# A change to a kernel

A Trainium2 kernel in raw Bass. Each change is traced through the code before it is run; then its result is given, and at the end why.

## The inputs

The reference program's inputs, by name, type and shape:

~~~text
x: float32 [32, 128, 128]
ctx_1024: float32 [32, 128, 128]
g_xattn: float32 [4]
g_ffn: float32 [4]
L0_xattn_Wq: float32 [128, 1024]
L0_xattn_bq: float32 [1024]
L0_xattn_Wk: float32 [128, 1024]
L0_xattn_bk: float32 [1024]
L0_xattn_Wv: float32 [128, 1024]
L0_xattn_bv: float32 [1024]
L0_xattn_Wo: float32 [1024, 128]
L0_xattn_bo: float32 [128]
L0_ffn_gate_w: float32 [8, 128]
L0_ffn_w1: float32 [8, 128, 128]
L0_ffn_b1: float32 [8, 128]
L0_ffn_w2: float32 [8, 128, 128]
L0_ffn_b2: float32 [8, 128]
L0_ffn_w3: float32 [8, 128, 128]
L0_ffn_b3: float32 [8, 128]
L0_ffn_sw1: float32 [256, 128]
L0_ffn_sw2: float32 [256, 128]
L0_ffn_sw3: float32 [128, 256]
L1_xattn_igate_kernel: float32 [384, 4]
L1_xattn_igate_bias: float32 [4]
L1_xattn_fgate_kernel: float32 [384, 4]
L1_xattn_fgate_bias: float32 [4]
L1_xattn_rms_scale: float32 [32]
L1_ffn_gate_w: float32 [8, 128]
L1_ffn_lb_bias: float32 [8]
L1_ffn_expert_gate_w: float32 [8, 64, 128]
L1_ffn_expert_up_w: float32 [8, 64, 128]
L1_ffn_expert_down_w: float32 [8, 128, 64]
L1_ffn_shared_gate_w: float32 [128, 128]
L1_ffn_shared_up_w: float32 [128, 128]
L1_ffn_shared_down_w: float32 [128, 128]
L2_xattn_ln_m_g: float32 [128]
L2_xattn_ln_m_b: float32 [128]
L2_xattn_ln_l_g: float32 [128]
L2_xattn_ln_l_b: float32 [128]
L2_xattn_Wq: float32 [128, 1024]
L2_xattn_Wkv: float32 [128, 2048]
L2_xattn_Wout: float32 [1024, 128]
L2_ffn_router_w: float32 [8, 128]
L2_ffn_router_b: float32 [8]
L2_ffn_fc1_w: float32 [8, 512, 128]
L2_ffn_fc1_b: float32 [8, 512]
L2_ffn_fc2_w: float32 [8, 128, 512]
L2_ffn_fc2_b: float32 [8, 128]
L2_ffn_layer_scale: float32 [8, 128]
L3_xattn_Wq: float32 [128, 128]
L3_xattn_Wk: float32 [128, 128]
L3_ffn_ln1_weight: float32 [128]
L3_ffn_ln1_bias: float32 [128]
L3_ffn_ln2_weight: float32 [128]
L3_ffn_ln2_bias: float32 [128]
L3_ffn_qkv_weight: float32 [192, 128]
L3_ffn_proj_weight: float32 [128, 128]
L3_ffn_router_weight: float32 [128, 8]
L3_ffn_moe_w1: float32 [8, 128, 256]
L3_ffn_moe_w2: float32 [8, 256, 128]
~~~

## The kernel

This version passes the check below. Parts that the changes do not touch are left out, as marked.

~~~python
from contextlib import ExitStack
import numpy as np
import concourse.bass as bass
from concourse import mybir
F32 = mybir.dt.float32
BF16 = mybir.dt.bfloat16
ALU = mybir.AluOpType
ACT = mybir.ActivationFunctionType
AX = mybir.AxisListType
ds = bass.ds
P = 128
NB = 32
# ... lines 13 to 16 left out
BANK = 512
LN_EPS = 1e-5
class Chain:
    def __init__(self, eng, sem, base=0):
        self.eng, self.sem, self.base, self.n = eng, sem, base, 0
# ... lines 22 to 27 left out
def wait_apart(eng, sem):
    eng.sem_inc(sem, 1)
def per_row(ap, n):
    return ap.unsqueeze(2).to_broadcast([ap.shape[0], ap.shape[1], n])
# ... lines 32 to 46 left out
    def sb(self, name, shape, dt=F32):
        return self.ctx.enter_context(self.nc.sbuf_tensor(f"{self.name}_{name}", shape, dt))
    def ps(self, name, shape, dt=F32):
        return self.ctx.enter_context(self.nc.psum_tensor(f"{self.name}_{name}_ps", shape, dt))
    def sem(self, name):
        sem = self.sem_ctx.enter_context(self.nc.semaphore(f"{self.name}_{name}"))
        if self.sem_ctx is not self.ctx:
            self.stage.sems.append(sem)
        return sem
# ... lines 56 to 63 left out
        for sem in last:
# ... lines 65 to 76 left out
    def wait(self, eng):
        eng.wait_ge(self.arrived, 16 * len(self.loads))
class KeysAhead:
# ... lines 80 to 92 left out
    def take(self, act, i):
# ... lines 94 to 97 left out
        act.activation(self.kept[i % n][:, :], self.banks[i % len(self.banks)][:, :], ACT.Copy).then_inc(self.taken, 1)
# ... lines 99 to 254 left out
def normalise(nc, k, name, source="x", twice=False, gain=None, shift=None, gate_w=None, logits=None, arriving=None,
              fetch=(), gains=None, attended=None):
    with ExitStack() as ctx:
# ... lines 258 to 283 left out
        with nc.Block() as block:
# ... lines 285 to 383 left out
            def _(act):
# ... lines 385 to 402 left out
                def take(g):
                    act.wait_ge(turned, g + 1)
                    place = k.cols[:, g * BANK:(g + 1) * BANK]
                    if gain is None:
                        act.activation(place, turned_ps[g % BANKS][:, :], ACT.Copy).then_inc(evacuated, 1)
# ... lines 408 to 441 left out
def normalise_measured(nc, k, name, twice=False, gain=None, shift=None, keep_rows=False, gate_w=None, columns=None,
# ... lines 443 to 447 left out
    with ExitStack() as ctx:
# ... lines 449 to 464 left out
        with nc.Block() as block:
# ... lines 466 to 532 left out
            def _(act):
# ... lines 534 to 543 left out
                def take(g):
# ... lines 545 to 551 left out
                    if gain is None:
                        act.activation(place, turned_cols, ACT.Copy).then_inc(evacuated, 1)
# ... lines 554 to 567 left out
def l0_attention(nc, k):
    H, DK = 16, 64
    C = H * DK // P
    SC = 1.0 / DK ** 0.5
    BODY, LAST_LAG = 2, 2
    LOOPS = (NB - 1 - LAST_LAG) // BODY
    with ExitStack() as ctx:
# ... lines 575 to 580 left out
        v = [s.sb(f"v{i}", [P, H, DK]) for i in two]
        probs = [s.sb(f"probs{i}", [P, H, P]) for i in two]
# ... lines 583 to 585 left out
        nm = s.sb("nm", [P, H])
        sums, inv = ([s.sb(f"{n}{i}", [P, H]) for i in two] for n in ("sums", "inv"))
# ... lines 588 to 591 left out
        (s_mm, v_mm, q_mm, k_mm, av_mm, y_mm, nm_ready, probs_done, v_out, q_ready,
         k_ready, inv_ready, v_ready, o_ready, x_done, bo_added, bq_ready, bo_ready) = (s.sem(n) for n in (
             "s_mm", "v_mm", "q_mm", "k_mm", "av_mm", "y_mm", "nm_ready",
             "probs_done", "v_out", "q_ready", "k_ready", "inv_ready", "v_ready", "o_ready", "x_done", "bo_added",
# ... lines 596 to 599 left out
        def wait(eng, sem, q, per_tile, value):
            n = q * (BODY * per_tile) + value
            if not isinstance(q, int) or n >= 1:
                eng.wait_ge(sem, n)
        def schedule(eng, steps):
            def run(q, c):
                for step, behind in steps:
                    if not isinstance(q, int) or 0 <= q * BODY + c - behind < NB:
                        step(q, c - behind)
            for c in range(-1, LAST_LAG):
                run(0, c)
            with eng.Fori(0, LOOPS) as q:
                for c in range(LAST_LAG, LAST_LAG + BODY):
                    run(q, c)
            for c in range(LAST_LAG, NB + LAST_LAG - LOOPS * BODY):
                run(LOOPS, c)
        def tile(q, c):
            return (q * BODY + c) % NB
        with nc.Block() as block:
            zero_last_stage(block, k)
            @block.sync
            def _(sp):
# ... lines 622 to 625 left out
                schedule(sp, [(load, -1)])
            @block.tensor
            def _(pe):
# ... lines 629 to 649 left out
                def scores(q, c):
                    wait(pe, q_ready, q, 2, 2 * (c + 1))
                    wait(pe, k_ready, q, 2, 2 * (c + 1))
                    wait(pe, probs_done, q, H, H * c)
# ... lines 654 to 660 left out
                def apply(half):
                    def run(q, c):
                        if half == 0:
                            wait(pe, probs_done, q, H, H * (c + 1))
                            wait(pe, v_ready, q, 1, c + 1)
                        if half == 0:
                            wait(pe, x_done, q, 1, c)
                        else:
                            wait(pe, o_ready, q, 2, 2 * c)
# ... lines 670 to 676 left out
                def output(q, c):
                    wait(pe, o_ready, q, 2, 2 * (c + 1))
# ... lines 679 to 682 left out
                schedule(pe, [(scores, 0), (values, 0), (apply(0), 1), (apply(1), 1), (queries, -1), (keys, -1),
                              (output, 1)])
            @block.scalar
            def _(act):
                w.wait(act)
                def exps(half):
# ... lines 689 to 696 left out
                def take_output(half):
                    def run(q, c):
                        wait(act, av_mm, q, 2, 2 * c + half + 1)
                        act.activation(oT[:, 4 * half:4 * half + 4, :],
                                       av_ps[half][:, :].rearrange("p (c n) -> p c n", c=4), ACT.Copy).then_inc(o_ready, 1)
# ... lines 702 to 709 left out
                schedule(act, [(exps(0), 0), (take_output(0), 1), (exps(1), 0), (take_output(1), 1), (take_keys, -1)])
            @block.gpsimd
            def _(pool):
# ... lines 713 to 718 left out
                def scale_values(q, c):
                    wait(pool, v_out, q, 2, 2 * (c + 1))
                    wait(pool, inv_ready, q, 1, c + 1)
                    pool.tensor_tensor(v[c % 2][:, :, :], v[c % 2][:, :, :], per_row(inv[c % 2][:, :], DK), ALU.mult
                                       ).then_inc(v_ready, 1)
                schedule(pool, [(add_bias, 0), (scale_values, 0)])
            @block.vector
            def _(dve):
# ... lines 727 to 745 left out
                def take_queries(q, c):
                    for half in two:
                        wait(dve, q_mm, q, 2, 2 * c + half + 1)
                        dve.scalar_tensor_tensor(out=qT[:, 4 * half:4 * half + 4, :],
                                                 in0=proj[half][:, :].rearrange("p (c n) -> p c n", c=4), scalar=SC,
                                                 in1=per_row(bq_scaled[:, 4 * half:4 * half + 4], P),
                                                 op0=ALU.mult, op1=ALU.add).then_inc(q_ready, 1)
                def invert(q, c):
                    wait(dve, probs_done, q, H, H * (c + 1))
                    wait(dve, v_ready, q, 1, c - 1)
                    dve.reciprocal(inv[c % 2][:, :], sums[c % 2][:, :]).then_inc(inv_ready, 1)
                def add_output(q, c):
# ... lines 758 to 760 left out
                    dve.scalar_tensor_tensor(out=xt, in0=av_ps[0][:, 0:D], scalar=k.tg[:, 0:1], in1=xt,
                                             op0=ALU.mult, op1=ALU.add).then_inc(x_done, 1)
                def measure(q, c):
                    wait(dve, x_done, q, 1, c + 1)
                    dve.bn_stats(k.stats[:, ds(tile(q, c), 1), :].rearrange("p o s -> p (o s)"),
                                 k.x[:, ds(tile(q, c), 1), :].rearrange("p o d -> p (o d)")).then_inc(k.measured, 1)
                schedule(dve, [(maxima(0), 0), (add_output, 2), (take_values(0), 0), (maxima(1), 0), (take_values(1), 0),
                               (take_queries, -1), (invert, 0), (measure, 2)])
def top_two(link, dve, k, p, rest, eq, first, best, sel):
    for i, src in enumerate((p, rest)):
        link(dve.tensor_reduce(best[i][:, :], src[:, :, :], AX.X, ALU.max))
        link(dve.tensor_tensor(eq[:, :, :], src[:, :, :], per_row(best[i][:, :], E), ALU.is_equal))
        link(dve.tensor_tensor(eq[:, :, :], eq[:, :, :], per_group(k.rank[:, :], NB), ALU.mult))
        link(dve.tensor_reduce(first[:, :], eq[:, :, :], AX.X, ALU.max))
        link(dve.tensor_tensor(sel[i][:, :, :], eq[:, :, :], per_row(first[:, :], E), ALU.is_equal))
# ... lines 776 to 778 left out
def l0_mixture(nc, k):
# ... lines 780 to 783 left out
    AHEAD = 4
    with ExitStack() as ctx:
# ... lines 786 to 822 left out
        with nc.Block() as block:
# ... lines 824 to 973 left out
            def _(act):
# ... lines 975 to 977 left out
                def sum_ahead(g):
                    act.wait_ge(x2_mm, g + 1)
                    act.activation(acc[g][:, :], x2_ps[g % 2][:, :], ACT.Copy).then_inc(ahead_summed, 1)
                for g in range(AHEAD):
                    for c in range(SH):
# ... lines 983 to 990 left out
                        act.activation(x3[c][:, :], x3_ps[n % 2][:, :], ACT.Copy).then_inc(x3_kept, 1)
# ... lines 992 to 1018 left out
            def _(dve):
                link = Chain(dve, chain)
                link(dve.tensor_reduce(red[:, :], k.logits[:, :, :], AX.X, ALU.max))
                dve.tensor_tensor(p[:, :, :], k.logits[:, :, :], per_row(red[:, :], E), ALU.subtract).then_inc(shifted, 1)
# ... lines 1023 to 1025 left out
                link(dve.tensor_tensor(p[:, :, :], p[:, :, :], per_row(red[:, :], E), ALU.mult))
# ... lines 1027 to 1090 left out
def l1_gates(nc, k):
    NH = 4
# ... lines 1093 to 1235 left out
def l1_attention(nc, k):
    NH, HD = 4, 32
    SC = HD ** -0.5
    PAIRS = NB // 2
    with ExitStack() as ctx:
# ... lines 1241 to 1250 left out
        den, inv, ss, rs = ([s.sb(f"{n}{i}", [P, 2 * NH]) for i in two] for n in ("den", "inv", "ss", "rs"))
        hid, sq, scaled = ([s.sb(f"{n}{i}", [P, 2 * NH, HD]) for i in two] for n in ("hid", "sq", "scaled"))
        s_ps = s.ps("s", [P, NH, BANK])
        o_ps = [s.ps(f"o{i}", [P, BANK]) for i in two]
# ... lines 1255 to 1261 left out
        (w_in, filled, made, scale_made, v_ready, m_masked, s_mm, av_mm, d_ready, c_ready, den_step, hid_ready, sq_ready,
         summed, var_ready, rs_ready, weighed, scaled_ready, x_done) = (s.sem(n) for n in (
             "w_in", "filled", "made", "scale_made", "v_ready", "m_masked", "s_mm", "av_mm", "d_ready", "c_ready", "den_step",
             "hid_ready", "sq_ready", "summed", "var_ready", "rs_ready", "weighed", "scaled_ready", "x_done"))
# ... lines 1266 to 1276 left out
        with nc.Block() as block:
# ... lines 1278 to 1340 left out
            def _(pe):
# ... lines 1342 to 1350 left out
                def apply(n):
# ... lines 1352 to 1357 left out
                    for h in range(NH):
                        at = (j * NH + h) * (HD + 1)
                        ins = pe.matmul(o_ps[b % 2][:, at:at + HD + 1], c[n % 2][:, h, :], v_all[:, n, h, :],
# ... lines 1361 to 1386 left out
            def _(act):
                def take_ahead(job):
                    act.wait_ge(kv_mm, job + 1)
                    wait_slot(act, job)
                    act.activation(kept[job % SLOTS][:, :], kv_ps[job % 2][:, :], ACT.Copy).then_inc(act_kept, 1)
# ... lines 1392 to 1409 left out
            def _(dve):
# ... lines 1411 to 1423 left out
                def sums(b):
                    o = o_ps[b % 2][:, 0:2 * NH * (HD + 1)].rearrange("p (h d) -> p h d", h=2 * NH)
# ... lines 1426 to 1431 left out
                    dve.reciprocal(inv[i][:, :], den[i][:, :]).then_inc(den_step, 1)
# ... lines 1433 to 1435 left out
                    dve.tensor_tensor(hid[i][:, :, :], o[:, :, 0:HD], per_row(inv[i][:, :], HD), ALU.mult
# ... lines 1437 to 1445 left out
                def add(b):
# ... lines 1447 to 1449 left out
                    dve.tensor_tensor(scaled[i][:, :, :], scaled[i][:, :, :], per_row(rs[i][:, :], HD), ALU.mult
# ... lines 1451 to 1453 left out
                    dve.tensor_tensor(xt, xt, scaled[i][:, :, :], ALU.add).then_inc(x_done, 1)
                def measure(b):
                    dve.wait_ge(x_done, b + 1)
# ... lines 1457 to 1476 left out
def l1_mixture(nc, k):
    PAIRS, NC, RING = E // 2, E // 2 + 1, 4
    FIRST_KEYS, LATER_KEYS = 14, 3
    with ExitStack() as ctx:
# ... lines 1481 to 1511 left out
        with nc.Block() as block:
# ... lines 1513 to 1627 left out
            def _(act):
# ... lines 1629 to 1637 left out
                for g in range(NG):
                    act.wait_ge(mask_turned, g + 1)
                    act.activation(mask_rows[:, g * BANK:(g + 1) * BANK], y_ps[g % 2][0:E, :], ACT.Copy).then_inc(mask_taken, 1)
# ... lines 1641 to 1656 left out
            def _(dve):
# ... lines 1658 to 1668 left out
                link(dve.tensor_tensor(p[:, :, :], p[:, :, :], per_row(red[:, :], E), ALU.mult))
# ... lines 1670 to 1727 left out
def l2_attention(nc, k):
    H, DK, KV = 16, 64, 2 * P
    H8, Q4 = 8, 4
    SC = DK ** -0.5
    ROUNDS = NB * H // H8
    BODY, FIRST, LAST_LAG = 2, 4, 2
    LOOPS = (ROUNDS - 1 - FIRST) // BODY
    TILE = 1 / BODY
    two = range(2)
    with ExitStack() as ctx:
# ... lines 1738 to 1748 left out
        nm, sums, inv = ([[s.sb(f"{n}{i}{a}", [P, 2, 2]) for a in two] for i in two] for n in ("nm", "sums", "inv"))
# ... lines 1750 to 1752 left out
        (k_mm, q_mm, p_mm, v_mm, y_mm, s_mm, av_mm, k_ready, q_ready, p0_ready, p1_ready, v_ready, x_done,
         nm_ready, probs_done, inv_ready, scaled, t_ready, o_ready) = (s.sem(n) for n in (
             "k_mm", "q_mm", "p_mm", "v_mm", "y_mm", "s_mm", "av_mm", "k_ready", "q_ready", "p0_ready", "p1_ready",
             "v_ready", "x_done", "nm_ready", "probs_done", "inv_ready", "scaled", "t_ready", "o_ready"))
        def wait(eng, sem, q, per_round, value, most=None):
            n = q * int(BODY * per_round) + value
            if isinstance(q, int) and most is not None:
                n = min(n, most)
            if not isinstance(q, int) or n >= 1:
                eng.wait_ge(sem, n)
        def schedule(eng, steps):
            def run(q, c):
                for step, behind in steps:
                    if not isinstance(q, int) or 0 <= q * BODY + c - behind < ROUNDS:
                        step(q, c - behind)
            for c in range(-2, FIRST):
                run(0, c)
            with eng.Fori(0, LOOPS) as q:
                for c in range(FIRST, FIRST + BODY):
                    run(q, c)
            for c in range(FIRST, ROUNDS + LAST_LAG - LOOPS * BODY):
                run(LOOPS, c)
# ... lines 1775 to 1782 left out
        with nc.Block() as block:
            zero_last_stage(block, k)
            @block.sync
            def _(sp):
# ... lines 1787 to 1795 left out
                schedule(sp, [(load_keys, -2), (load_values, 0)])
            @block.gpsimd
            def _(pool):
                def scale(q, c, a):
                    wait(pool, inv_ready, q, 2, 2 * c + a + 1)
                    p = probs[c % 2][a]
                    pool.tensor_tensor(p[:, :, :], p[:, :, :],
                                       per_row(inv[c % 2][a][:, :, :].rearrange("p i o -> p (i o)"), KV), ALU.mult
# ... lines 1804 to 1808 left out
                schedule(pool, [(place_tile, 1), (part(scale, 0), 0), (part(scale, 1), 0)])
            @block.tensor
            def _(pe):
# ... lines 1812 to 1825 left out
                def apply(q, c):
# ... lines 1827 to 1830 left out
                    wait(pe, o_ready, q, 1, c)
# ... lines 1832 to 1839 left out
                def keys(q, c, a):
                    if a == 0:
                        wait(pe, x_done, q, 1, c - 3)
# ... lines 1843 to 1856 left out
                def turn_probs(q, c, a):
                    wait(pe, scaled, q, 2, 2 * c + a + 1)
                    for j in two:
                        if a == 1:
                            wait(pe, p1_ready if j else p0_ready, q, 2, 2 * c + 1)
                        elif last(q, c):
                            wait(pe, p1_ready if j else x_done, q, 1 + j, 2 * c if j else c - 1)
# ... lines 1864 to 1883 left out
                def output(q, c):
                    wait(pe, o_ready, q, 1, c + 1)
                    wait(pe, p0_ready, q, 2, 2 * (c + 2), most=2 * ROUNDS)
                    if isinstance(q, int) and q * BODY + c == ROUNDS - 1:
                        wait(pe, x_done, q, 1, c)
# ... lines 1889 to 1892 left out
                schedule(pe, [(scores, 0), (apply, 2), (part(keys, 0), -1), (queries, -1), (part(keys, 1), -1),
# ... lines 1894 to 1896 left out
            def _(act):
                def exps(a, odd):
# ... lines 1899 to 1906 left out
                def take_keys(q, c, a):
                    wait(act, k_mm, q, 2, 2 * c + a + 1)
                    wait(act, s_mm, q, 4, 4 * (c - 2) + 2 * (a + 1))
                    act.activation(kT[c % 2][:, 1, 2 * a:2 * a + 2, :], side[2 * a][:, 0:2 * P].rearrange("p (i s) -> p i s", i=2),
                                   ACT.Copy).then_inc(k_ready, 1)
                def take_p(q, c, a):
                    wait(act, p_mm, q, 4, 4 * c + 2 * a + 1)
                    wait(act, av_mm, q, 1, c)
                    act.activation(pT[a][0][:, :, :], side[0][:, :].rearrange("p (h s) -> p h s", h=Q4), ACT.Copy
                                   ).then_inc(p0_ready, 1)
                def take_output(q, c):
                    wait(act, av_mm, q, 1, c + 1)
                    wait(act, y_mm, q, 1, c)
                    act.activation(oT[:, :, :], av_ps[:, :].rearrange("p (i s) -> p i s", i=4), ACT.Copy
                                   ).then_inc(o_ready, 1)
                schedule(act, [(exps(0, 0), 0), (exps(0, 1), 0), (take_output, 2), (part(take_keys, 0), -1), (exps(1, 0), 0),
                               (part(take_keys, 1), -1), (part(take_p, 0), 1), (exps(1, 1), 0), (part(take_p, 1), 1)])
            @block.vector
            def _(dve):
# ... lines 1926 to 1937 left out
                def take_p(q, c, a):
# ... lines 1939 to 1947 left out
                def invert(q, c, a):
                    wait(dve, probs_done, q, H8, H8 * c + 4 * (a + 1))
                    dve.reciprocal(inv[c % 2][a][:, :, :], sums[c % 2][a][:, :, :]).then_inc(inv_ready, 1)
                def add_output(q, c):
                    wait(dve, y_mm, q, 1, c + 1)
                    wait(dve, x_done, q, 1, c)
                    xt = k.x[:, ds(tile(q, c), 1), :].rearrange("p o d -> p (o d)")
                    dve.scalar_tensor_tensor(out=xt, in0=side[0][:, 0:D], scalar=k.tg[:, 2:3], in1=xt,
                                             op0=ALU.mult, op1=ALU.add).then_inc(x_done, 1)
                def measure(q, c):
                    if c % 2:
                        wait(dve, x_done, q, 1, c + 1)
                        dve.bn_stats(k.stats[:, ds(tile(q, c), 1), :].rearrange("p o s -> p (o s)"),
                                     k.x[:, ds(tile(q, c), 1), :].rearrange("p o d -> p (o d)")).then_inc(k.measured, 1)
                schedule(dve, [(maxima, 0), (take_queries, -1), (part(invert, 0), 0), (part(take_p, 0), 1),
                               (part(take_values, 0), 1), (part(take_p, 1), 1), (part(take_values, 1), 1),
                               (part(invert, 1), 0), (add_output, 2), (measure, 2)])
def last_mixture(nc, k, name, gate, capacity, w):
    with ExitStack() as ctx:
        s = Space(nc, ctx, name, k)
        w1, w2 = w.w1, w.w2
        CH, OB = 2, 4
# ... lines 1970 to 1978 left out
        o_ps = [s.ps(f"o{i}", [P, BANK]) for i in range(OB)]
# ... lines 1980 to 1984 left out
        with nc.Block() as block:
# ... lines 1986 to 2002 left out
            def _(pe):
# ... lines 2004 to 2011 left out
                def output(g, u):
# ... lines 2013 to 2015 left out
                    for j in range(G4):
                        for i in range(CH):
                            ins = pe.matmul(o_ps[u % OB][:, j * D:(j + 1) * D], hidden[u % 2][:, i, j * P:(j + 1) * P],
# ... lines 2019 to 2056 left out
            def _(dve):
                link = Chain(dve, chain)
                link(dve.tensor_reduce(red[:, :], k.logits[:, :, :], AX.X, ALU.max))
                dve.tensor_tensor(p[:, :, :], k.logits[:, :, :], per_row(red[:, :], E), ALU.subtract).then_inc(shifted, 1)
# ... lines 2061 to 2063 left out
                link(dve.tensor_tensor(p[:, :, :], p[:, :, :], per_row(red[:, :], E), ALU.mult))
# ... lines 2065 to 2070 left out
                for i in range(2):
                    link(dve.tensor_tensor(eq[:, :, :] if i else rest[:, :, :], sel[i][:, :, :], per_row(best[i][:, :], E),
# ... lines 2073 to 2092 left out
                def add(g, u):
# ... lines 2094 to 2100 left out
                    for j in range(G4):
                        xt = k.x[:, ds(g * G4 + j, 1), :].rearrange("p o d -> p (o d)")
                        dve.scalar_tensor_tensor(out=xt, in0=o_ps[u % OB][:, j * D:(j + 1) * D],
# ... lines 2104 to 2110 left out
def l3_attention(nc, k):
    H, DA, ROUNDS = 16, 8, 4
    Q4, NQ = 4, 4
    SC = DA ** -0.5
    BODY = 4
    LAST_LAG = 3
    AHEAD = 4
    FIRST = BODY
    LOOPS = (NB - AHEAD - FIRST) // BODY
# ... lines 2120 to 2125 left out
    with ExitStack() as ctx:
# ... lines 2127 to 2132 left out
        WV = 32
        v = [s.sb(f"v{i}", [P, H, WV]) for i in range(4)]
        oT = s.sb("oT", [P, BANK])
        qT, kT = s.sb("qT", [P, P]), [s.sb(f"kT{i}", [P, Q4, P]) for i in two]
        score = [s.sb(f"score{i}", [P, H, P]) for i in range(4)]
        work = s.sb("work", [P, H, P])
        top = [s.sb(f"top{i}", [P, ROUNDS, H, 8]) for i in two]
        nm = [s.sb(f"nm{i}", [P, H]) for i in two]
        probs = [s.sb(f"probs{i}", [P, H, P]) for i in two]
# ... lines 2142 to 2148 stand in the diff
        base = k.l1f_w.w_down[:, 0:GT, :]
        w_stage, w_sum = [s.sb(f"l2w_stage{i}", [P, GT, E]) for i in two], s.sb("l2w_sum", [P, NB])
        wT = s.sb("l2wT", [E, WIDE])
        bias_out = s.sb("l2bias_out", [P, GT, D])
        stats = s.sb("stats", [P, GT, 6])
        dif, both, spread, mean, rstd, shift = (s.sb(n, [P, GT]) for n in (
# ... lines 2155 to 2168 left out
        place = spare(score[2], 0, E, LQ)
        capacity = int(1.2 * (NB * P // E + 1))
        ov_ps, p_ps, o2_ps, misc_ps = (s.ps(n, [P, BANK]) for n in ("o", "p", "l2o", "misc"))
        s_ps = [s.ps(f"s{i}", [P, BANK]) for i in two]
        h_ps = [s.ps(f"l2h{i}", [P, BANK]) for i in two]
# ... lines 2174 to 2180 stand in the diff
             "filled", "v_ready", "q_mm", "q_ready", "s_mm", "s_ready", "found", "nm_ready",
             "probs_done", "compared", "masked", "p_mm", "p_ready", "av_mm", "inv_ready", "o_ready", "x_done"))
        (chain, carry_made, shifted, exped, queue_ready, counted, routed) = (s.sem(n) for n in (
            "chain", "carry_made", "shifted", "exped", "queue_ready", "counted", "routed"))
        (summed, h_mm, act_done, o_mm, y_ready, x_added, w_staged, wT_mm, wT_ready, bias_mm, bias_ready,
         base_step, measured, norm_step, norm_done, turned, cols_ready) = (s.sem(n) for n in (
             "summed", "h_mm", "act_done", "o_mm", "y_ready", "x_added", "w_staged", "wT_mm", "wT_ready",
             "bias_mm", "bias_ready", "base_step", "measured", "norm_step", "norm_done", "turned", "cols_ready"))
        FINDS = (2 * ROUNDS - 1) * H
        BASE_STEPS, NORM_STEPS = 3, 10
        def wait(eng, sem, q, per_element, value):
            n = q * int(BODY * per_element) + value
            if not isinstance(q, int) or n >= 1:
                eng.wait_ge(sem, n)
        def schedule(eng, steps, loops=LOOPS, first=-AHEAD, draining=None):
            def run(q, c):
                drain = draining and isinstance(q, int) and q * BODY + c >= NB
                for step, behind in draining if drain else steps:
                    if not isinstance(q, int) or 0 <= q * BODY + c - behind < NB:
                        step(q, c - behind)
            for c in range(first, FIRST):
                run(0, c)
            if loops:
                with eng.Fori(0, loops) as q:
                    for c in range(FIRST, FIRST + BODY):
                        run(q, c)
            for c in range(FIRST, NB + LAST_LAG - loops * BODY):
                run(loops, c)
# ... lines 2209 to 2226 left out
        def for_part(step, n):
            return lambda q, c: step(q, c, n)
        with nc.Block() as block:
            zero_last_stage(block, k)
            @block.sync
            def _(sp):
# ... lines 2233 to 2240 left out
                schedule(sp, [(load, -2)])
# ... lines 2242 to 2244 left out
            def _(pool):
# ... lines 2246 to 2248 left out
                for t in v:
                    pool.memset(t[:, :, :], 0.0).then_inc(v_blank, 1)
                for i, t in enumerate(v):
                    pool.wait_ge(v_blank, i + 1)
                    pool.memset(t[:, :, DA:DA + 1], 1.0).then_inc(filled, 1)
                pool.wait_ge(filled, 4)
                def negate_max(q, c, half):
                    hs = slice(H // 2 * half, H // 2 * (half + 1))
                    wait(pool, found, q, FINDS, FINDS * c + FINDS // 2 * (half + 1))
                    wait(pool, probs_done, q, H, H * (c - 1))
                    pool.tensor_scalar(nm[c % 2][:, hs], top[c % 2][:, 0, hs, 0:1].rearrange("p h o -> p (h o)"), -1.0,
                                       None, ALU.mult).then_inc(nm_ready, 1)
                def take_v(q, c):
                    wait(pool, v_loaded[c % 2], q, 8, 16 * (c // 2 + 1))
                    wait(pool, av_mm, q, NQ, NQ * (c - 3))
                    pool.tensor_scalar(v[c % 4][:, :, 0:DA], v_raw[c % 2][:, :].rearrange("p (h d) -> p h d", h=H),
                                       k.tg[:, 3:4], None, ALU.mult).then_inc(v_ready, 1)
                def mask(q, c, half):
                    for n in range(NQ // 2 * half, NQ // 2 * (half + 1)):
# ... lines 2268 to 2271 left out
                            h = Q4 * n + i
                            ins = pool.tensor_scalar(above[:, i, :], score[c % 4][:, h, :],
                                                     top[c % 2][:, ROUNDS - 1, h, 7:8], None, ALU.is_ge)
                        ins.then_inc(compared, 1)
                        wait(pool, compared, q, NQ, NQ * c + n + 1)
                        wait(pool, probs_done, q, H, H * c + Q4 * n + Q4)
# ... lines 2278 to 2284 stand in the diff
                def stage_weights(q, g):
                    wait(pool, y_ready, q, PARTS, GT * PARTS * (g - 1))
                    wait(pool, wT_mm, q, GROUP, g - 1)
                    if g == 0:
                        pool.wait_ge(routed, 1)
# ... lines 2290 to 2341 left out
                schedule(pool, [(for_part(negate_max, 0), 1), (for_part(negate_max, 1), 1), (in_group(norm_scale, 1), 2 - AHEAD),
                                (take_v, -1), (for_part(mask, 0), 1), (for_part(mask, 1), 1),
                                (add_experts, 1 - AHEAD), (in_group(add_base, 1), -AHEAD),
                                (in_group(stage_weights, 0), -AHEAD), (add_attention, 3)], loops=0,
                         draining=[(add_attention, 3), (for_part(negate_max, 0), 1), (for_part(mask, 0), 1),
                                   (first_powers, 2)])
            @block.tensor
            def _(pe):
# ... lines 2350 to 2368 left out
                    wait(pe, p_ready, q, NQ, NQ * c + n)
                    for i in range(Q4):
                        ins = pe.transpose(p_ps[:, i * P:(i + 1) * P], probs[c % 2][:, Q4 * n + i, :], k.ident[:, :])
                    ins.then_inc(p_mm, 1)
                def apply(q, c, n):
                    wait(pe, p_ready, q, NQ, NQ * c + n + 1)
# ... lines 2375 to 2380 stand in the diff
                                        start=True, stop=True)
                    ins.then_inc(av_mm, 1)
                def turn_out(q, c):
                    wait(pe, o_taken, q, 1, c + 1)
                    for n in range(NQ):
                        ins = pe.transpose(ov_ps[:, n * P:(n + 1) * P], oT[:, n * P:(n + 1) * P], k.ident[:, :])
                    ins.then_inc(o_turned, 1)
# ... lines 2388 to 2473 left out
                schedule(pe, [(for_part(output, 0), 1 - AHEAD), (for_part(hide, 0), -AHEAD), (for_part(hide, 1), -AHEAD),
                              (for_part(output, 1), 1 - AHEAD), (for_part(turn_probs, 0), 2),
                              (in_group(turn_rows, 1), 2 - AHEAD),
                              (for_part(hide, 2), -AHEAD), (for_part(hide, 3), -AHEAD), (for_part(apply, 0), 2),
                              (for_part(turn_probs, 1), 2), (queries, -1), (for_part(hide, 4), -AHEAD),
                              (for_part(hide, 5), -AHEAD), (for_part(apply, 1), 2), (for_part(turn_probs, 2), 2),
                              (for_part(scores, 0), -1), (for_part(hide, 6), -AHEAD), (for_part(hide, 7), -AHEAD),
                              (in_group(bias_rows, 1), -AHEAD),
                              (for_part(apply, 2), 2), (for_part(turn_probs, 3), 2), (in_group(turn_weights, 0), -AHEAD),
                              (for_part(apply, 3), 2), (for_part(scores, 2), -1), (turn_out, 2)], first=0)
            @block.scalar
            def _(act):
# ... lines 2486 to 2489 left out
                def take_cols(q, g):
                    wait(act, turned, q, GROUP, g + 1)
                    act.activation(k.cols[:, ds(first_tile(q, g) * P, WIDE)], misc_ps[:, 0:WIDE], ACT.Copy).then_inc(cols_ready, 1)
                def take_p(q, c, n):
                    wait(act, p_mm, q, NQ, NQ * c + n + 1)
                    wait(act, av_mm, q, NQ, NQ * c + n - 1)
                    act.activation(pT[n % 2][:, :, :], p_ps[:, :].rearrange("p (h s) -> p h s", h=Q4), ACT.Copy
                                   ).then_inc(p_ready, 1)
                def take_o(q, c):
# ... lines 2499 to 2504 stand in the diff
                    if u % GT == 0:
                        wait(act, w_staged, q, GROUP, u // GT + 1)
                    for n in range(2 * GT):
                        e = expert(u, 2 * x + n // GT)
                        ins = act.activation(y[x][:, n, :], output_bank(u, x)[:, n * D:(n + 1) * D], ACT.Copy,
                                             scale=w_stage[u // GT % 2][:, n % GT, e:e + 1])
                    ins.then_inc(y_ready, 1)
                def exps(q, c, n):
# ... lines 2513 to 2519 left out
                def take_queries(q, c):
                    wait(act, q_mm, q, 1, c + 1)
                    wait(act, s_mm, q, NQ, NQ * c)
                    act.activation(qT[:, :], q_ps, ACT.Copy).then_inc(q_ready, 1)
                def take_scores(q, c, n):
                    wait(act, compared, q, NQ, NQ * (c - 3))
                    for i in two:
                        wait(act, s_mm, q, NQ, NQ * c + n + i + 1)
                        act.activation(score[c % 4][:, Q4 * (n + i):Q4 * (n + i) + Q4, :],
                                       s_ps[i][:, :].rearrange("p (r s) -> p r s", r=Q4), ACT.Copy, scale=SC
# ... lines 2530 to 2542 left out
                def take_weights(q, g):
                    wait(act, wT_mm, q, GROUP, g + 1)
                    wait(act, bias_mm, q, GROUP, g)
                    act.activation(wT[:, :], misc_ps[0:E, 0:WIDE], ACT.Copy).then_inc(wT_ready, 1)
                def take_bias(q, g):
                    wait(act, bias_mm, q, GROUP, g + 1)
                    wait(act, base_step, q, BASE_STEPS * GROUP, BASE_STEPS * g)
                    act.activation(bias_out[:, :, :], misc_ps[:, 0:WIDE].rearrange("p (t d) -> p t d", t=GT), ACT.Copy
# ... lines 2551 to 2564 left out
                take_y(0, 0, 0)
                gelus(1, 6, 8)
                take_weights(0, 0)
                take_y(0, 0, 1)
                take_y(0, 1, 0)
                take_bias(0, 0)
                gelus(2, 0, 1)
                take_y(0, 1, 1)
# ... lines 2573 to 2578 left out
                gelus(2, 6, 7)
                take_scores(0, 0, 0)
                gelus(2, 7, 8)
                take_y(0, 2, 0)
                take_scores(0, 0, 2)
                gelus(3, 0, 2)
# ... lines 2585 to 2591 stand in the diff
                               (in_group(take_cols, 1), 2 - AHEAD),
                               (for_part(gelu, 2), -AHEAD), (for_part(gelu, 3), -AHEAD), (for_part(take_p, 1), 2),
                               (take_queries, -1), (for_part(gelu, 4), -AHEAD), (for_part(gelu, 5), -AHEAD),
# ... lines 2595 to 2601 stand in the diff
            def _(dve):
                w.wait(dve)
                wf.wait(dve)
                link = Chain(dve, chain)
                link(dve.tensor_tensor(k.logits[:, :, :], k.logits[:, :, :], per_group(router_bias, NB), ALU.add))
                link(dve.tensor_reduce(red, k.logits[:, :, :], AX.X, ALU.max))
                dve.tensor_tensor(p, k.logits[:, :, :], per_row(red, E), ALU.subtract).then_inc(shifted, 1)
# ... lines 2609 to 2611 left out
                link(dve.tensor_tensor(p, p, per_row(red, E), ALU.mult))
# ... lines 2613 to 2624 left out
                for i in two:
                    dve.tensor_tensor(queued[:, i, :, :], sel[i], per_row(chosen[:, i, :], E), ALU.mult).then_inc(queue_ready, 1)
# ... lines 2627 to 2641 left out
                for i in two:
                    dve.tensor_tensor(sel[i], sel[i], per_row(best[i], E), ALU.mult).then_inc(chain, 1)
# ... lines 2644 to 2649 left out
                def cutoffs(q, c, half):
                    t = top[c % 2]
                    n = FINDS // 2 * half
                    first = H // 2 * half
# ... lines 2654 to 2657 left out
                    for step in range(2 * ROUNDS - 1):
                        for h in range(first, first + H // 2):
# ... lines 2660 to 2666 left out
                            ins.then_inc(found, 1)
                            n += 1
                        if (half, step) == (1, 2) and c == NB - 1:
                            divide(q, c - 2)
                def divide(q, c):
# ... lines 2672 to 2680 stand in the diff
                    for j in range(GT):
                        xt = k.x[:, ds(first_tile(q, g) + j, 1), :].rearrange("p o d -> p (o d)")
                        dve.bn_stats(stats[:, j, :], xt).then_inc(measured, 1)
                def negate_last(q, c):
                    hs = slice(H // 2, H)
# ... lines 2686 to 2692 left out
                def mask_last(q, c):
# ... lines 2694 to 2696 left out
                    for h in range(H // 2, H):
                        dve.wait_ge(probs_done, H * c + h + 1)
# ... lines 2699 to 2703 left out
                def measure_rows(q, c):
                    early = 12
                    tiles = range(early, NB - 1) if c == NB - 1 else range(early)
                    for t in tiles:
                        dve.wait_ge(x_done, t + 1)
# ... lines 2709 to 2712 left out
                schedule(dve, [(divide, 3), (for_part(cutoffs, 0), 0), (for_part(cutoffs, 1), 0),
                               (in_group(measure, 1), 1 - AHEAD)], loops=0,
                         draining=[(divide_last, 3), (negate_last, 1), (mask_last, 2), (measure_rows, 2)])
def l3_block_attention(nc, k):
    H, GK, R, HD, S, PJ = 16, 4, 4, 8, NB, 4
# ... lines 2718 to 2720 left out
    with ExitStack() as ctx:
# ... lines 2722 to 2728 left out
        WV = R * HD + R
# ... lines 2730 to 2733 left out
        score = [s.sb(f"score{i}", [P, H, S]) for i in two]
        mx = [s.sb(f"mx{i}", [P, H]) for i in two]
        inv = s.sb("inv", [P, GK, R])
        pT = s.sb("pT", [P, GK, P])
        ao, aoT = s.sb("ao", [P, H, HD]), s.sb("aoT", [P, P])
# ... lines 2739 to 2743 left out
        o_ps = out_ps[:, 0:GK * WV].rearrange("p (g w) -> p g w", g=GK)
# ... lines 2745 to 2749 left out
        (filled, made, staged, k_mm, v_mm, q_ready, k_ready, v_ready, s_mm, s_out, maxed, shifted, exped,
         inv_ready, p_mm, p_ready, o_mm, ao_ready, aoT_mm, aoT_ready, y_mm, y_ready) = (s.sem(n) for n in (
             "filled", "made", "staged", "k_mm", "v_mm", "q_ready", "k_ready", "v_ready", "s_mm",
             "s_out", "maxed", "shifted", "exped", "inv_ready", "p_mm", "p_ready", "o_mm", "ao_ready",
             "aoT_mm", "aoT_ready", "y_mm", "y_ready"))
        NN = P // PJ
        def wait(eng, sem, q, per_n, value):
            n = q * (BODY * per_n) + value
            if not isinstance(q, int) or n >= 1:
                eng.wait_ge(sem, n)
        def schedule(eng, steps, between=None):
            for c in range(-2, BODY):
                for step, behind in steps:
                    if c - behind >= 0:
                        step(0, c - behind)
            with eng.Fori(0, NN // BODY - 1) as q:
                for c in range(BODY, 2 * BODY):
                    for step, behind in steps:
                        step(q, c - behind)
            if between is not None:
                between()
            for c in range(BODY, 2 * BODY):
                for step, behind in steps:
                    if c - behind < BODY:
                        step(NN // BODY - 1, c - behind)
        def first_position(q, c):
            return ((q * BODY + c) % NN) * PJ
        with nc.Block() as block:
            zero_last_stage(block, k)
            @block.sync
            def _(sp):
# ... lines 2781 to 2805 left out
                schedule(sp, [(store, 3)], take_most)
                sp.wait_ge(att_in, 32 + 16 * PJ * TAIL)
            @block.gpsimd
            def _(pool):
# ... lines 2810 to 2821 left out
                for j in range(PJ):
                    pool.wait_ge(made, 3 + j)
                    part = causal[S * j:S * j + S, :, :].rearrange("p g (r t) -> p (g r) t", r=R)
                    pool.affine_select(out=part, in_=part, compare_op=ALU.is_ge, fill=-3e38,
                                       base=0, pattern=[[0, H], [-1, S]], channel_multiplier=1).then_inc(made, 1)
# ... lines 2827 to 2830 left out
                def gather(q, c):
# ... lines 2832 to 2835 left out
                    wait_apart(pool, k.waited_pool)
                    pool.tensor_copy(stage4[c % 2][:, :, :, :],
                                     stage[c % 2][:, :, :].unsqueeze(2).to_broadcast([P, PJ, R, S])).then_inc(staged, 1)
                def shift(q, c):
                    t = score[c % 2]
                    wait(pool, maxed, q, 1, c + 1)
                    pool.tensor_tensor(t[:, :, :], t[:, :, :], per_row(mx[c % 2][:, :], S), ALU.subtract
# ... lines 2843 to 2849 left out
                schedule(pool, [(gather, -2), (join, 3), (shift, 0)])
            @block.tensor
            def _(pe):
# ... lines 2853 to 2886 left out
                def apply(q, c):
# ... lines 2888 to 2890 left out
                    for j in range(PJ):
                        for g in range(GK):
                            ins = pe.matmul(o_ps[S * j:S * j + S, g, :], pT[:, g, S * j:S * j + S], v[c % 4][:, j, g, :],
# ... lines 2894 to 2904 left out
                schedule(pe, [(scores, 0), (project, -1), (turn_out, 2), (turn_probs, 1), (values, -1), (output, 2), (apply, 1)])
            @block.scalar
            def _(act):
                def exps(q, c):
                    wait(act, shifted, q, 1, c + 1)
                    act.activation(score[c % 2][:, :, :], score[c % 2][:, :, :], ACT.Exp).then_inc(exped, 1)
                def take_p(q, c):
                    wait(act, p_mm, q, 1, c + 1)
                    wait(act, o_mm, q, 1, c)
                    act.activation(pT[:, :, :], p_ps[:, :].rearrange("p (g s) -> p g s", g=GK), ACT.Copy
                                   ).then_inc(p_ready, 1)
                def take_turned(q, c):
                    wait(act, aoT_mm, q, 1, c + 1)
                    wait(act, y_mm, q, 1, c)
                    act.activation(aoT[:, :], aoT_ps, ACT.Copy).then_inc(aoT_ready, 1)
                def take_out(q, c):
                    wait(act, y_mm, q, 1, c + 1)
                    wait(act, y_stored[c % 4], q, 4, 16 * (c // 4))
                    act.activation(y[c % 4][:, 0:D], y_ps, ACT.Copy).then_inc(y_ready, 1)
                def take_q(q, c):
                    wait(act, k_mm, q, 1, c + 1)
                    wait(act, s_mm, q, 1, c - 1)
                    act.activation(qT[c % 2][:, :], q_ps, ACT.Copy).then_inc(q_ready, 1)
                schedule(act, [(take_q, -1), (take_turned, 2), (take_p, 1), (take_out, 2), (exps, 0)])
            @block.vector
            def _(dve):
                dve.wait_ge(made, 3 + PJ + 4)
                w.wait(dve)
                def take_k(q, c):
                    wait(dve, q_ready, q, 1, c + 1)
                    wait(dve, s_mm, q, 1, c - 1)
                    dve.tensor_tensor(kT[c % 2][:, :, :], per_group(k_ps, R), per_row(head_of[:, :], P), ALU.mult
# ... lines 2937 to 2951 left out
                def divide(q, c):
                    wait(dve, o_mm, q, 1, c + 1)
                    dve.reciprocal(inv[:, :, :], o_ps[:, :, R * HD:WV]).then_inc(inv_ready, 1)
                    wait(dve, inv_ready, q, 1, c + 1)
                    wait(dve, aoT_mm, q, 1, c)
                    dve.tensor_tensor(ao[:, :, :].rearrange("p (g r) d -> p g r d", g=GK),
                                      o_ps[:, :, 0:R * HD].rearrange("p g (r d) -> p g r d", r=R),
                                      inv[:, :, :].unsqueeze(3).to_broadcast([P, GK, R, HD]), ALU.mult).then_inc(ao_ready, 1)
# ... lines 2960 to 2962 left out
                schedule(dve, [(soften, 0), (take_k, -1), (take_v, -1), (measure, 3), (divide, 1)])
def program(nc, d, out, first=0, last=99):
    with ExitStack() as ctx:
# ... lines 2966 to 2988 left out
        k.waited_pe, k.waited_pool, k.waited_dve = (s.sem(f"waited_{n}") for n in ("pe", "pool", "dve"))
# ... lines 2990 to 3051 left out
        both = np.concatenate([a.pop(f"L1_ffn_expert_{n}_w").reshape(4, 128, 128),
                               a.pop(f"L1_ffn_shared_{n}_w")[None]])
# ... lines 3054 to 3095 left out
~~~

## The check

Each version is built for the chip and then run in the instruction-level simulator with its race detector on. The run must end, and the outputs must be finite and agree with the reference within bounds. A version can fail by a data race, a semaphore race, a deadlock, NaN or inf, wrong values, a read of memory that it has not written, or a refusal by the build. The simulator fills memory that was never written with NaN and refuses most reads of bytes that still belong to an earlier tile.

## Change 1, to the kernel above

~~~diff
--- before.py
+++ after.py
@@ -2142,7 +2142,7 @@
         above = s.sb("above", [P, Q4, P])
         pT = [s.sb(f"pT{i}", [P, Q4, P]) for i in two]
         inv = s.sb("inv", [P, H])
-        o_norm = s.sb("o_norm", [P, H, DA])
+        o_raw, o_norm = s.sb("o_raw", [P, H, DA]), s.sb("o_norm", [P, H, DA])
         hidden = [k.arena2[:, i * CHUNKS * WIDE:(i + 1) * CHUNKS * WIDE].rearrange("p (c n) -> p c n", c=CHUNKS)
                   for i in range(EX)]
         y = [k.l1f_w.w_gate[:, 0:G4, :], k.l1f_w.w_up[:, 0:G4, :]]
@@ -2174,7 +2174,7 @@
         q_ps = s_ps[1][:, 0:P]
         prefix_ps, total_ps, early_ps = p_ps, ov_ps, s_ps[1]
         o_ps = ov_ps[:, :].rearrange("p (h d) -> p h d", h=H)
-        v_blank, o_taken, o_turned = s.sem("v_blank"), s.sem("o_taken"), s.sem("o_turned")
+        v_blank, o_taken, o_turned, o_read = s.sem("v_blank"), s.sem("o_taken"), s.sem("o_turned"), s.sem("o_read")
         k_loaded, v_loaded = ([s.sem(f"{n}_loaded{i}") for i in two] for n in "kv")
         (filled, v_ready, q_mm, q_ready, s_mm, s_ready, found, nm_ready, probs_done, compared,
          masked, p_mm, p_ready, av_mm, inv_ready, o_ready, x_done) = (s.sem(n) for n in (
@@ -2278,7 +2278,13 @@
                         pool.tensor_tensor(probs[c % 2][:, hs, :], probs[c % 2][:, hs, :], above[:, :, :], ALU.mult
                                            ).then_inc(masked, 1)
                 def add_attention(q, c):
+                    wait(pool, inv_ready, q, 1, c + 1)
                     wait(pool, o_ready, q, 1, c + 1)
+                    wait(pool, x_done, q, 1, c)
+                    wait_apart(pool, k.waited_pool)
+                    pool.tensor_tensor(o_norm[:, :, :], o_raw[:, :, :], per_row(inv[:, :], DA), ALU.mult
+                                       ).then_inc(o_read, 1)
+                    wait(pool, o_read, q, 1, c + 1)
                     xt = k.x[:, ds(tile(q, c), 1), :].rearrange("p o d -> p (o d)")
                     pool.tensor_tensor(xt, xt, o_norm[:, :, :].rearrange("p h d -> p (h d)"), ALU.add
                                        ).then_inc(x_done, 1)
@@ -2375,6 +2381,7 @@
                     if n == 0:
                         wait(pe, v_ready, q, 1, c + 1)
                         wait(pe, o_ready, q, 1, c)
+                        wait(pe, inv_ready, q, 1, c)
                     for i in range(Q4):
                         h = Q4 * n + i
                         ins = pe.matmul(ov_ps[WV * i:WV * i + WV, n * P:(n + 1) * P], v[c % 4][:, h, :], pT[n % 2][:, i, :],
@@ -2499,6 +2506,10 @@
                     wait(act, av_mm, q, NQ, NQ * (c + 1))
                     wait(act, o_turned, q, 1, c)
                     act.activation(oT[:, :], ov_ps[:, :], ACT.Copy).then_inc(o_taken, 1)
+                def take_out(q, c):
+                    wait(act, inv_ready, q, 1, c + 1)
+                    wait(act, o_read, q, 1, c)
+                    act.activation(o_raw[:, :, :], o_ps[:, :, 0:DA], ACT.Copy).then_inc(o_ready, 1)
                 def take_y(q, u, x):
                     wait(act, o_mm, q, PARTS, PARTS * u + x + 1)
                     wait(act, x_added, q, ADDS, ADDS * (u - 1) + 2 * (x + 1))
@@ -2585,7 +2596,7 @@
                 take_y(0, 2, 1)
                 gelus(3, 2, 8)
                 take_bias(0, 1)
-                schedule(act, [(for_part(exps, 0), 1), (for_part(exps, 1), 1), (for_part(take_y, 0), 1 - AHEAD),
+                schedule(act, [(take_out, 3), (for_part(exps, 0), 1), (for_part(exps, 1), 1), (for_part(take_y, 0), 1 - AHEAD),
                                (for_part(exps, 2), 1), (for_part(exps, 3), 1),
                                (in_group(norm_rows, 1), 2 - AHEAD), (for_part(gelu, 0), -AHEAD), (for_part(gelu, 1), -AHEAD),
                                (for_part(take_p, 0), 2), (for_part(take_y, 1), 1 - AHEAD),
@@ -2595,7 +2606,7 @@
                                (for_part(take_p, 2), 2), (for_part(take_scores, 0), -1), (for_part(gelu, 6), -AHEAD),
                                (for_part(gelu, 7), -AHEAD), (in_group(take_bias, 1), -AHEAD),
                                (for_part(take_p, 3), 2), (in_group(take_weights, 0), -AHEAD), (take_o, 2), (for_part(take_scores, 2), -1)], first=0,
-                         draining=[(for_part(take_p, 0), 2), (for_part(exps, 0), 1), (for_part(exps, 1), 1), (for_part(take_p, 1), 2),
+                         draining=[(take_out, 3), (for_part(take_p, 0), 2), (for_part(exps, 0), 1), (for_part(exps, 1), 1), (for_part(take_p, 1), 2),
                                    (for_part(take_p, 2), 2), (for_part(take_p, 3), 2), (take_o, 2), (for_part(exps, 2), 1),
                                    (for_part(exps, 3), 1)])
             @block.vector
@@ -2672,9 +2683,6 @@
                     wait(dve, o_turned, q, 1, c + 1)
                     wait(dve, x_done, q, 1, c)
                     dve.reciprocal(inv[:, :], o_ps[:, :, DA:DA + 1].rearrange("p h o -> p (h o)")).then_inc(inv_ready, 1)
-                    wait(dve, inv_ready, q, 1, c + 1)
-                    dve.tensor_tensor(o_norm[:, :, :], o_ps[:, :, 0:DA], per_row(inv[:, :], DA), ALU.mult
-                                      ).then_inc(o_ready, 1)
                 def measure(q, g):
                     wait(dve, x_added, q, ADDS, ADDS * GT * (g + 1))
                     wait(dve, norm_step, q, NORM_STEPS * GROUP, NORM_STEPS * g)
~~~

### Trace

1. Hunks in order.
- Memory: adds `o_raw`, an SBUF tile [P, 16, 8] of F32, 512 bytes per partition, before `o_norm`.
- Semaphores: adds `o_read`.
- Pool `add_attention`: waits `inv_ready` c+1, `o_ready` c+1 and `x_done` c, calls `wait_apart`, multiplies `o_raw` by `inv` into `o_norm` (`o_read`), waits `o_read` c+1, then does the old add.
- PE `apply`, n == 0: adds a wait `inv_ready` c.
- Scalar `take_out`: new, copies `o_ps[:, :, 0:DA]` to `o_raw`, increments `o_ready`.
- Scalar schedule: `(take_out, 3)` goes first in both the normal and the draining list.
- Vector `divide`: loses its `inv_ready` wait and the multiply that incremented `o_ready`.

2. Operands. `o_ps` views `ov_ps` [P, 512] as [P, 16, 32], so 0:8 gives [P, 16, 8], the shape of `o_raw`. ScalarE may read PSUM, and its output is in SBUF. GpSimd now takes `o_raw`, a broadcast of `inv` to [P, 16, 8], and `o_norm`. The `s.sb` calls put all three in SBUF, so the PSUM ban for GpSimd is not met. The extent is 128 partitions throughout. Growth is 512 bytes and one semaphore; the space total cannot be formed from the printed lines.

3. Does every tile c get exactly one `take_out`? LOOPS = (32-4-4)//4 = 6. Scalar runs with first=0: iterations 0..3, then the Fori over 4..27, then q=6 with c=4..10, that is 28..34. At iteration 3 it is `take_out(0)`, in the loop tiles 1..24, at 28..31 tiles 25..28, and while draining at 32, 33, 34 tiles 29, 30, 31. That is thirty-two increments of `o_ready`. In the loop a wait is q*4 + value; for q=0, iteration 4, c=1: `inv_ready` 2, `o_read` 1. For q=3, iteration 18, tile 15: 16 and 15. At the last tile they are 32 and 31. The numbers agree with the tile indices.

4. Is `inv_ready` raised once per tile? `divide` has lag 3 on Vector, and `cutoffs` for c=31, half 1, step 2 calls `divide(q, 29)`. At iteration 32 draining calls `divide_last`, whose body is left out; the same one-per-tile count was already needed for `o_ready`, because both increments stood in `divide` and Pool waited for c+1. If `divide_last` calls `divide`, both semaphores are covered. No second printed increment of `inv_ready` or `o_ready` exists, so each has one incrementing engine.

5. Can PE overwrite the bank under a reader? `turn_out(c)` transposes into `ov_ps` and raises `o_turned`. Vector waits `o_turned` c+1, then its reciprocal reads. Scalar waits `inv_ready` c+1, so its PSUM read begins after Vector's completed: two engines never read that bank at once. `apply(c+1)` at n=0 waits `o_ready` c+1 and `inv_ready` c+1, and the first of these follows Scalar's completed read. Parts 1..3 are behind it on PE. Both readers are fenced.

6. Is `o_raw` overwritten while Pool reads it? `take_out(c)` waits `o_read` c, which arrives on completion of the multiply of tile c-1. For c=0 the wait is dropped and nothing has read yet. Pool's read of tile c waits `o_ready` c+1, so it sees the first write too, never blank bytes.

7. `inv` has moved from a same-engine reader to Pool. Vector's write for tile c waits `x_done` c. That increment comes from Pool's add of tile c-1, which stands behind `wait(pool, o_read, q, 1, c + 1)` evaluated for tile c-1, hence after the multiply that read `inv` finished. For tile 1: `x_done` 1 follows `o_read` 1. The old value is dead before it is replaced.

8. `o_norm`: Pool waits `x_done` c before writing, so the previous add has finished reading; then `wait(pool, o_read, q, 1, c + 1)` stands between write and read. The Trainium skill's GPSIMD page says consecutive Pool instructions do not hold back each other's cores; here explicit waits separate both pairs.

9. Did anything rely on `o_ready` having come from Vector? `bn_stats` in `measure` reads `k.x` tiles that Pool later overwrites. Pool still waits `inv_ready` c+1, incremented by a later Vector instruction, the same strength of edge as the old `o_ready`. PE likewise gets `inv_ready` c back. In `measure_rows` Vector waits `x_done` itself. The edges taken away are put back by name.

10. Does the blocking wait at the head of Scalar's iteration i close a cycle? `take_out(i-3)` needs `divide(i-3)`, at the head of Vector's iteration i, which needs `turn_out(i-3)` at the end of PE's iteration i-1 and `add_attention(i-4)` at the end of Pool's i-1. The PE one needs `take_o(i-3)`, in Scalar's i-1. The Pool one needs `take_out(i-4)`, at the head of Scalar's i-1, and comes behind `mask(i-2)`, fed by the exps of Scalar's i-1. Vector's i-1 needs scores taken at Scalar's i-2 and experts added at Pool's i-1. All lie in earlier Scalar work, so the chain descends. For i=3: `take_out(0)` needs only iteration 2 and `divide(0)`.

11. PE in iteration i: `apply(i-2)`, n=0, waits for `take_out(i-3)`, Scalar's first step, which needs nothing from PE's iteration i. Vector's `x_done` wait there is the one it already had.

12. Draining. `divide(29)`, inside Vector's iteration 31, needs `x_done` 29, from `add_attention(28)` at Pool's 31, fed by `take_out(28)` at the head of Scalar's 31 and `divide(28)` at the head of Vector's 31. At 32, `take_out(29)` needs `inv_ready` 30, from that mid-cutoff divide, before any exps of tile 31; `cutoffs(31)` needs scores already taken. At 33, Vector's list starts with `divide_last(30)`, ahead of `mask_last(31)` and of `measure_rows`, whose last wait is `x_done` 31. That comes from `add_attention(30)`, fed by `take_out(30)`. At 34, tile 31 follows the same path after `x_done` 31. Nothing waits backwards, given that `divide_last` is divide without the repeat.

13. `wait_apart` adds 1 to `k.waited_pool`, as `gather` in a later stage does; no printed line waits on it, and only Pool is seen to increment it. `o_read` is made through `s.sem` like the others. Arithmetic is the same: (o * 1/den) in F32, only through a copy.

14. Weighing. No fault was found in the printed lines. The riskiest new access is Pool's read of `inv`, closed by `wait(dve, x_done, q, 1, c)` before the reciprocal, with Pool's own `o_read` wait before its add. What remains is 512 bytes of space and the hidden body of `divide_last`. The forecast is that the version should pass.

Verdict before the run: it passes the check (chance of passing: 86 in 100).

### Result

The version passed the check.

## Why change 1 passed

A near version failed with a data race:

~~~text
PsumBankConflict: PSUM bank conflict (core 0): Activation READ(l3a_o_ps) and the earlier DVE READ(l3a_o_ps) both use PSUM bank 0, partitions 0-31, and nothing orders them: the earlier instruction is DVE instruction #2433 and engine Activation is only synchronized with DVE instructions through #2318.
Prior Instruction I-16778 : DVE Reciprocal wait:S[l3a_o_turned]>=1 out=[dt.float32@l3a_inv_set:[[16, 128], [1, 16]]] in=[dt.float32@l3a_o_ps_set+8:[[512, 128], [32, 16]]]  update:S[l3a_inv_ready]++1
[cut]
~~~

From that version to this one:

~~~diff
--- before.py
+++ after.py
@@ -2508,5 +2508,5 @@
                     act.activation(oT[:, :], ov_ps[:, :], ACT.Copy).then_inc(o_taken, 1)
                 def take_out(q, c):
-                    wait(act, o_turned, q, 1, c + 1)
+                    wait(act, inv_ready, q, 1, c + 1)
                     wait(act, o_read, q, 1, c)
                     act.activation(o_raw[:, :, :], o_ps[:, :, 0:DA], ACT.Copy).then_inc(o_ready, 1)
~~~

`o_ps` is a view of `ov_ps`. Before the change only Vector read it there, for the reciprocal and the multiply. The change splits these reads over two engines: `divide` still takes the reciprocal from columns `DA:DA + 1`, and Scalar's `take_out` copies columns `0:DA`. The columns are disjoint but lie in the same bank.

The deciding rule is in the message and on the Trainium skill's PSUM page: two engines must not access one bank and quadrant at once, even when both read. `wait(act, inv_ready, q, 1, c + 1)` keeps it. `inv_ready` rises when the reciprocal completes, so the copy starts afterwards.

In the near version `take_out` waited for `o_turned` c + 1, the same condition as in `divide`. One PE increment released both readers. The message names that pair: the Activation read of `l3a_o_ps` and DVE `Reciprocal` I-16778, which waits for `l3a_o_turned` >= 1 (tile 0) and updates `l3a_inv_ready`, bank 0, with nothing ordering them. The one-line difference puts the missing edge in.

PE's next `apply` waits for `o_ready` c and `inv_ready` c, so the overwrite follows both reads. By the skill page, colliding reads on trn2 raise an error and mostly return wrong data; no chip run is shown.

The trace in hindsight. The forecast was right. Step 5 decided it: Scalar waits `inv_ready` c+1, so "two engines never read that bank at once"; the near run fails on exactly that pair. Step 14 ranked Pool's read of `inv` as riskiest, and the near run points instead to the bank in step 5. Recounted: `take_out` runs for 1 + 24 + 4 + 3 = 32 tiles, and tile 15 waits for 16 and 15. Steps 4, 12 and 14 rested on the left-out body of `divide_last`; the pass settles that it raises the counts the last tiles need. It also settles the doubt about space.

To carry over. When one engine's reads of a PSUM tile are split between two engines and share a bank and quadrant, check that the second reader waits for the first reader's completion, not only for the producer, even if the columns are disjoint and both only read.
